# A change to a kernel

A Trainium2 kernel in raw Bass. Each change is traced through the code before it is run; then its result is given, and at the end why.

## The inputs

The reference program's inputs, by name, type and shape:

~~~text
L0_attn_x: float32 [4, 1024, 128]
L0_attn_wq: float32 [128, 32]
L0_attn_bq: float32 [32]
L0_attn_wqc: float32 [32, 0]
L0_attn_bqc: float32 [0]
L0_attn_wqr: float32 [128, 128]
L0_attn_bqr: float32 [128]
L0_attn_wkv: float32 [128, 32]
L0_attn_bkv: float32 [32]
L0_attn_wkr: float32 [128, 128]
L0_attn_bkr: float32 [128]
L0_attn_wkc: float32 [32, 0]
L0_attn_bkc: float32 [0]
L0_attn_wv: float32 [32, 128]
L0_attn_bv: float32 [128]
L0_attn_wo: float32 [128, 128]
L0_attn_bo: float32 [128]
L0_ffn_ln_scale: float32 [128]
L0_ffn_ln_bias: float32 [128]
L0_ffn_gate_w: float32 [8, 128]
L0_ffn_Wg: float32 [8, 128, 256]
L0_ffn_Wu: float32 [8, 128, 256]
L0_ffn_Wd: float32 [8, 256, 128]
L0_ffn_sWg: float32 [128, 256]
L0_ffn_sWu: float32 [128, 256]
L0_ffn_sWd: float32 [256, 128]
~~~

## The kernel

This version passes the check below. Parts that the changes do not touch are left out, as marked.

~~~python
from contextlib import ExitStack
import numpy as np
import concourse.bass as bass
from concourse import mybir
F32 = mybir.dt.float32
F32R = mybir.dt.float32r
BF16 = mybir.dt.bfloat16
I32 = mybir.dt.int32
ALU = mybir.AluOpType
ACT = mybir.ActivationFunctionType
AX_X = mybir.AxisListType.X
P = 128
B, S, E = 4, 1024, 128
H, HD = 16, 8
DC = 32
NE, INTER = 8, 256
# ... lines 17 to 19 left out
CT = 512
NT = CT // P
CHUNKS = B * S // CT
PAIRS = CHUNKS // 2
GH = 4
NG = H // GH
G = B * NG
# ... lines 27 to 32 left out
DMA = 16
TOKENS = B * S
PICKS = 2 * TOKENS
REGION = TOKENS + P
TILES = PICKS // P + NE
SPARE = NE * REGION
SLOTS = SPARE + NE * P
XW = P + 2
COL_W, COL_ID = P, P + 1
# ... lines 42 to 46 left out
def wait(eng, sem, value):
    if not isinstance(value, int) or value > 0:
        eng.wait_ge(sem, value)
# ... lines 50 to 63 left out
STEPS = [
# ... lines 65 to 75 left out
NS = len(STEPS)
# ... lines 77 to 105 left out
    slots, at = [[] for _ in range(GH * NS)], 0
    for i, item in enumerate(seq):
        at = max(at, i * (GH * NS - 1) // max(N_ITEMS, len(seq)))
# ... lines 109 to 128 left out
def units():
    seq = []
    for c in range(CHUNKS):
        if c >= 4:
            seq += [("tile", 2 * (c - 4) + i, 0) for i in range(2)]
# ... lines 134 to 139 stand in the diff
    first = UNITS.index(("tile", LEFT_P + 2, 0))
    plan = [[("sum", 0)], [("stats", 0)], [("shift", 0), ("sum", 1)], [("stats", 1)], [("shift", 1), ("sum", 2), ("row", 0)],
# ... lines 142 to 147 left out
def wide_order():
    order, n = [], 0
    for g in range(-1, G):
        for slot, items in enumerate(wide_items(g)):
            for kind, off, which in items:
                order.append((g, slot, kind, g + off, which, n))
# ... lines 154 to 159 stand in the diff
def used_after(kind, g, which):
    return next(n + 1 for _, _, k, gg, w, n in WIDE if (k, gg, w) == (kind, g, which))
def block_kernel(nc, x_d, wq_d, wqs_d, bq_d, wk_d, wks_d, bk_d, wkv_d, bkv_d, wv_d, bv_d, wo_d, bo_d,
# ... lines 163 to 166 left out
    xs_d = nc.dram_tensor("sorted_rows", (SLOTS, XW), F32, kind="Internal").ap()
    xm_d = nc.dram_tensor("x_mid", (CHUNKS, P, NT, E), F32, kind="Internal").ap()
    xf_d = nc.dram_tensor("xf_turned", (CHUNKS, P, CT), F32, kind="Internal").ap()
# ... lines 170 to 172 left out
    with ExitStack() as top:
        ps = top.enter_context(nc.psum_tensor("ps", [P, 8, CT], F32))
# ... lines 175 to 177 left out
        def sem(stack, name):
            return stack.enter_context(nc.semaphore(name))
        w_gu = sb(top, "w_gu", [P, NE + 1, 2 * INTER])
        w_hi = sb(top, "w_hi", [P, NE + 1, 2 * INTER], F32R)
        w_lo = sb(top, "w_lo", [P, NE + 1, 2 * INTER], F32R)
# ... lines 183 to 200 left out
        wide_used = sem(top, "wide_used")
# ... lines 202 to 207 left out
        late_in = sem(top, "late_in")
        ident_ok = sem(top, "ident_ok")
        passed_dve = sem(top, "passed_dve")
        LATE = 10
# ... lines 212 to 259 left out
        with ExitStack() as one:
# ... lines 261 to 278 left out
            rest = sb(one, "rest", [P, 2, 2, CT])
# ... lines 280 to 304 left out
            B_XT, B_C, B_V = 0, 5, 6
            block = one.enter_context(nc.Block())
            @block.sync
            def _(sp):
# ... lines 309 to 343 left out
            def _(pool):
# ... lines 345 to 387 left out
            def _(act):
# ... lines 389 to 431 left out
            def _(dve):
# ... lines 433 to 475 left out
            def _(pe):
# ... lines 477 to 515 left out
        xfT = sb(top, "rows_turned", [P, 2, CT])
        xs_early = sb(top, "rows", [P, 2, 2, NT, XW])
# ... lines 518 to 533 left out
        earlier = sb(top, "earlier", [P, P], BF16)
# ... lines 535 to 545 left out
        down_in = sem(top, "down_in")
# ... lines 547 to 556 left out
        at_kept = sem(top, "at_kept")
        projected = sem(top, "projected")
# ... lines 559 to 562 left out
        normed = [sem(top, f"normed{k}") for k in range(2)]
        mid_ok = sem(top, "mid_ok3")
        mid_out = [sem(top, f"mid_out{p}") for p in range(2)]
        xf_out = [sem(top, f"xf_out{p}") for p in range(2)]
# ... lines 567 to 829 left out
        with ExitStack() as two:
# ... lines 831 to 837 left out
            hi_ok = sem(two, "hi_ok")
            lo_ok = sem(two, "lo_ok")
# ... lines 840 to 846 left out
            pv_done = sem(two, "pv_done")
# ... lines 848 to 851 left out
            TILE_RING = 9
            BATCH = 8
            q_words = q_space[:].rearrange("p r h s -> p (r h s)").bitcast(F32)
            k_words = k_space[:].rearrange("p r h s -> p (r h s)").bitcast(F32)
# ... lines 856 to 861 stand in the diff
            xt = x_words[:, 0:TILE_RING * 2 * XW].rearrange("p (r i w) -> p r i w", r=TILE_RING, w=XW)
            yt = x_words[:, TILE_RING * 2 * XW:TILE_RING * 2 * (XW + E)].rearrange("p (r i e) -> p r i e", r=TILE_RING, e=E)
            places = [x_words[:, TILE_RING * 2 * (XW + E) + 2 * CT * c:TILE_RING * 2 * (XW + E) + 2 * CT * (c + 1)] for c in range(3)]
            places += [k_words[:, 8 * CT:10 * CT]] + [x_words[:, 2 * CT * c:2 * CT * (c + 1)] for c in range(CHUNKS - OUT_FIRST)]
            y_in = [a.rearrange("p (k t e) -> p k t e", k=2, e=E) for a in places]
            empty = sb(two, "empty", [P, XW])
            x_hi = sb(two, "rows_hi", [P, 2, CT], F32R)
            x_lo = sb(two, "rows_lo", [P, 2, CT], F32R)
# ... lines 870 to 897 left out
            x_hi_ok = sem(two, "x_hi_ok")
            x_lo_ok = sem(two, "x_lo_ok")
            xf_back = [sem(two, f"xf_back{i}") for i in range(2)]
# ... lines 901 to 904 left out
            normed2 = sem(two, "normed2")
# ... lines 906 to 911 stand in the diff
            first_table = sem(two, "first_table")
            late_table = sem(two, "late_table")
            held_ok = sem(two, "held_ok")
            empty_ok = sem(two, "empty_ok")
            pad_ok = sem(two, "pad_ok")
            padded = sem(two, "padded")
# ... lines 918 to 931 left out
            y_got = [sem(two, f"y_got{k}_{c}") for k in range(2) for c in range(CHUNKS)]
            z_ok = sem(two, "z_ok")
# ... lines 934 to 940 stand in the diff
            block = two.enter_context(nc.Block())
            def of_group(g):
                return [(p, *e) for p, e in enumerate(WIDE) if e[0] == g]
            def bank_of(p):
                return 2 * (p % 2)
            def y_sent_until(r, q):
                return DMA * 2 * (q // TILE_RING + 1)
            def get_y(eng, c, k):
                rows = slice(TOKENS * k + CT * c, TOKENS * k + CT * (c + 1))
                eng.dma_start(y_in[c][:, k], y_d[rows].rearrange("(t p) e -> p t e", p=P)).then_inc(y_got[CHUNKS * k + c], DMA)
# ... lines 951 to 955 left out
            def gated_by(eng, u):
# ... lines 957 to 959 left out
                else:
                    eng.wait_ge(sh_hu, 2 * n + i + 1)
            def read_by(eng, u):
                kind, n, _ = UNITS[u]
                if kind == "tile":
                    eng.wait_ge(h_turned, n + 1)
                else:
                    eng.wait_ge(sh_down, n + 1)
            def kept_before(eng, u):
                for kind, n, i in reversed(UNITS[:u]):
                    if kind == "tile":
                        return eng.wait_ge(y_kept, 2 * n + 2)
                    if i == 1:
                        return eng.wait_ge(sh_kept, n + 1)
# ... lines 974 to 976 left out
            def _(sp):
                def load(g):
                    wait(sp, pv_done, NS * (g - RING + 1))
# ... lines 980 to 985 left out
                sp.wait_ge(wide_used, used_after("neg", 0, 0))
                place_neg(0)
                for dst, src in ((wo[:], wo_d), (bo_all[:], bo_d.partition_broadcast(P)), (gate[:], gate_d),
                                 (cols[:, 4:5], lns_d), (cols[:, 5:6], lnb_d), (tab[:], tab_d.partition_broadcast(P)),
                                 (w_gu[:, 0:NE, 0:INTER], wg_d.rearrange("e h i -> h e i")),
# ... lines 991 to 998 stand in the diff
                        for c in (2 * q, 2 * q + 1):
                            load_chunk(sp, c)
                    if (r, slot) == (2, 8):
# ... lines 1002 to 1009 left out
                for g in range(G):
# ... lines 1011 to 1013 left out
                    for slot in range(GH * NS):
                        side(g, slot)
                        for p, _, at, kind, gg, which, n in items:
                            if at == slot and kind == "neg":
                                sp.wait_ge(wide_used, n + 1)
# ... lines 1019 to 1039 stand in the diff
                    r = q % TILE_RING
                    if q >= TILE_RING:
                        sp.wait_ge(y_sent[r], y_sent_until(r, q - TILE_RING))
                    for i in range(2):
                        at = sp.snap(regs[2 * q + i - lo], min_val=0, max_val=SLOTS - P)
                        sp.dma_start(xt[:, r, i], xs_d[bass.ds(at, P), :]).then_inc(xt_in[r], DMA)
# ... lines 1046 to 1048 left out
                sp.wait_ge(pv_done, NS * G)
# ... lines 1050 to 1060 left out
                for e in range(NE):
                    at = sp.snap(regs[e], min_val=0, max_val=SPARE - P)
                    sp.dma_start(xs_d[bass.ds(at, P), :], empty[:]).then_inc(padded, DMA)
# ... lines 1064 to 1067 left out
                sp.wait_ge(padded, DMA * (NE + 1))
# ... lines 1069 to 1078 left out
                sp.wait_ge(x_lo_ok, A)
# ... lines 1080 to 1094 left out
            def _(pool):
                def split_neg(g):
# ... lines 1097 to 1099 left out
                    nc.gpsimd.tensor_scalar(n[0], m, -1.0, None, ALU.mult).then_inc(split, 1)
                    pool.wait_ge(split, 5 * g + 1)
                    nc.gpsimd.tensor_tensor(left[:], m, n[0], ALU.add).then_inc(split, 1)
                    pool.wait_ge(split, 5 * g + 2)
                    nc.gpsimd.tensor_scalar(n[1], left[:], -1.0, None, ALU.mult).then_inc(split, 1)
                    pool.wait_ge(split, 5 * g + 3)
                    nc.gpsimd.tensor_tensor(left[:], left[:], n[1], ALU.add).then_inc(split, 1)
                    pool.wait_ge(split, 5 * g + 4)
                    nc.gpsimd.tensor_scalar(n[2], left[:], -1.0, None, ALU.mult).then_inc(split, 1)
# ... lines 1109 to 1116 stand in the diff
                    if q >= 0 and r == 2 and s == 4:
                        root(pool, 1, 2 * q)
# ... lines 1119 to 1130 left out
                nc.gpsimd.memset(empty[:], 0.0).then_inc(empty_ok, 1)
                pool.wait_ge(empty_ok, 1)
                nc.gpsimd.iota(empty[:, COL_ID:COL_ID + 1], [[0, 1]], base=PICKS, channel_multiplier=1,
                               allow_small_or_imprecise_dtypes=True).then_inc(empty_ok, 1)
                for g in range(G):
                    for s in range(NS):
                        if DIAGS[s]:
                            pool.wait_ge(exp_ok, GH * NS * g + GH * (s + 1))
# ... lines 1139 to 1157 left out
                for k in range(2):
                    for c in (A, Z):
# ... lines 1160 to 1166 stand in the diff
                    if 0 <= lo < 2 * PAIR_T:
                        rows_sent(LAST, lo, min(each_time, 2 * PAIR_T - lo))
# ... lines 1169 to 1173 left out
            def _(act):
                def keep_out(g, half):
                    act.wait_ge(pv_done, NS * g + (HALF0, NS)[half])
                    if g > 0:
                        act.wait_ge(wide_used, used_after("out", g - 1, half))
                    act.activation(oT[:, half], ps[:, B_O], ACT.Copy).then_inc(oT_ok, 1)
                def rows_of(c):
                    return xf_in[:, c] if c < A else xfT[:, c % 2]
                def x_high(c):
                    if c < A:
                        act.wait_ge(xf_back[c > 1], DMA * (2, CHUNKS - 4)[c > 1])
                    else:
# ... lines 1186 to 1193 stand in the diff
                        if at == slot and kind in ("turn", "project", "xf"):
                            for i in range(2):
                                keep = {"turn": keep_at, "project": keep_proj, "xf": keep_xf}[kind]
                                keep(act, 2 * q + i, bank_of(p) + i)
                    for i in range(2):
                        c, t = 2 * q + i, slot - 24 - 6 * i
                        if r == 1 and 0 <= t < NT:
                            normalize(act, 0, c, at_rows(c), at_rows(c), [t])
                        if r == 2 and 0 <= t < NT:
# ... lines 1203 to 1210 stand in the diff
                        wait(act, pv_done, NS * g + s - PTN + 1)
                        for hh in range(GH):
                            n = GH * NS * g + GH * s + hh
                            act.wait_ge(score_ready, n + 1)
                            act.activation(expT[:, (NS * g + s) % PTN, hh, 0:width], ps[:, B_S + n % S_RING, 0:width],
                                           ACT.Exp, scale=SCALE).then_inc(exp_ok, 1)
# ... lines 1217 to 1221 left out
                def silu(u, c, i):
                    act.wait_ge(sh_gate, 2 * c + i + 1)
                    act.activation(gs[:, u % 2], ps[:, slot_bank(u)], ACT.Silu).then_inc(sh_silu, 1)
                def keep_shared(c):
                    act.wait_ge(sh_down, c + 1)
                    act.activation(shared[:, c].rearrange("p t e -> p (t e)"), ps[:, B_Y], ACT.Copy).then_inc(sh_kept, 1)
                def norm_proj(c):
                    normalize(act, 0, c, ps[:, B_PROJ[c % 2]].rearrange("p (t e) -> p t e", e=E), at_rows(c), range(NT))
                def keep_hi(q):
                    act.wait_ge(xt_turned, q + 1)
                    wait(act, gu_ok, 2 * (q - 1))
                    act.activation(t_hi[:, q % 2], ps[:, B_XT, 0:2 * P], ACT.Copy).then_inc(t_hi_ok, 1)
# ... lines 1234 to 1238 left out
                def keep_y(q):
# ... lines 1240 to 1242 left out
                    for i in range(2):
                        act.activation(yt[:, q % TILE_RING, i], ps[:, B_Y, P * i:P * (i + 1)], ACT.Copy,
                                       scale=xt[:, q % TILE_RING, i, COL_W:COL_W + 1]).then_inc(y_kept, 1)
                def chain(u):
                    if u == 2:
                        norm_proj(A)
                    if u == 3:
                        norm_proj(Z)
                    if u == 5:
                        norm_rows(act, A, range(NT))
                    if u == 6:
                        norm_rows(act, Z, range(NT))
                    if u == 7:
                        keep_xf(act, A, B_ONE)
                    if u == 8:
                        keep_xf(act, Z, B_ONE)
                    if u == 10:
                        exps(act, LAST)
                def out_norm(c):
                    wait(act, yo_ok, c - 1)
# ... lines 1263 to 1267 left out
                def keep_hT(q):
                    act.wait_ge(h_turned, q + 1)
                    act.wait_ge(y_made, q - 1)
# ... lines 1271 to 1277 stand in the diff
                        tile_silu(u, n)
                        if n + 2 < NP:
                            keep_hi(n + 2)
                    else:
# ... lines 1282 to 1299 stand in the diff
                    out_norm(c)
            @block.vector
            def _(dve):
                v.memset(ps[:, B_O, :], 0.0).then_inc(zeroed, 1)
                def join(g, n):
# ... lines 1305 to 1308 left out
                    dve.wait_ge(wide_used, n + 1)
# ... lines 1310 to 1320 left out
                def first_tiles(bank):
# ... lines 1322 to 1326 left out
                    v.tensor_tensor(over[:, :, 0:full], ps[0:1, bank, 0:NE].unsqueeze(2).to_broadcast([1, NE, full]),
                                    edge.unsqueeze(1).to_broadcast([1, NE, full]), ALU.is_ge).then_inc(first_table, 1)
# ... lines 1329 to 1358 left out
                    v.tensor_scalar(row_at[:, 0:FIRST_T], tl[:, 3], float(P), None, ALU.mult).then_inc(first_table, 1)
                    v.tensor_tensor(used[:, 2, 0:NE], used[:, 0, 0:NE], used[:, 1, 0:NE], ALU.subtract).then_inc(first_table, 1)
                def item(p, kind, g, which, n):
# ... lines 1362 to 1373 left out
                    elif kind == "max":
                        dve.wait_ge(wide_ready, n + 1)
                        if which == 0:
                            wait(dve, split, 5 * (g - 1))
# ... lines 1378 to 1380 left out
                    elif kind == "neg":
# ... lines 1382 to 1384 left out
                        v.tensor_copy(negT[:], psw[0:GH * 3 * QT, 2 * CT * odd:2 * CT * odd + P // 2]
                                      .bitcast(BF16)).then_inc(wide_used, 1)
                    elif kind == "out":
# ... lines 1388 to 1391 left out
                        dve.wait_ge(recip_ok, 2 * g + which + 1)
                        cols_of = slice(GH * HD * (g % NG), GH * HD * (g % NG + 1))
# ... lines 1394 to 1399 stand in the diff
                        return
# ... lines 1401 to 1417 left out
                    if at == (2, 20):
# ... lines 1419 to 1424 stand in the diff
                    if at == (3, routes[1]):
# ... lines 1426 to 1430 left out
                for p, e in enumerate(WIDE):
# ... lines 1432 to 1454 stand in the diff
                    for k in range(2):
                        dve.wait_ge(y_got[CHUNKS * k + c], DMA)
                        wait(dve, z_ok, (2 * c + 1) * k)
                        v.tensor_tensor(shared[:, c], shared[:, c], y_in[c][:, k], ALU.add).then_inc(z_ok, 1)
                def out_row(c):
                    dve.wait_ge(normed2, c + 1)
                    dve.wait_ge(mid_back, DMA * CHUNKS)
                    wait(dve, y_out[c % 2], DMA * (c // 2))
                    v.tensor_tensor(yo[:, c % 2], yn[:, c % 2], x_mid[:, c], ALU.add).then_inc(yo_ok, 1)
# ... lines 1464 to 1474 left out
                def out_shift(c):
                    dve.wait_ge(rstd2_ok, c + 1)
                    v.scalar_tensor_tensor(nb2[:, c], mv2[:, c, :, 0], -1.0, rstd2[:, c], ALU.mult, ALU.mult).then_inc(shifted2, 1)
                def gated(u, c, i):
                    dve.wait_ge(sh_up, 2 * c + i + 1)
                    dve.wait_ge(sh_silu, 2 * c + i + 1)
                    if u >= 2:
                        read_by(dve, u - 2)
                    v.tensor_tensor(hu[:, u % 2], gs[:, u % 2], ps[:, slot_bank(u) + 1], ALU.mult).then_inc(sh_hu, 1)
# ... lines 1484 to 1486 left out
                def keep_lo(q):
                    dve.wait_ge(t_hi_ok, q + 1)
                    v.tensor_tensor(t_lo[:, q % 2], ps[:, B_XT, 0:2 * P], t_hi[:, q % 2], ALU.subtract).then_inc(t_lo_ok, 1)
# ... lines 1490 to 1509 left out
                def late_tiles(part):
# ... lines 1511 to 1549 left out
                    if part == 2:
# ... lines 1551 to 1564 left out
                        v.scalar_tensor_tensor(row_at[:, FIRST_T:], tl2[:, 2], row0[:, 0:1], tab[0:1, T_DUMP:T_DUMP + LATE_T],
                                               ALU.add, ALU.add).then_inc(late_table, 1)
                def chain(u):
                    if u == 1:
                        rows_stats(A)
                    if u == 2:
                        shift(dve, 0, A)
                        rows_stats(Z)
                    if u == 3:
                        shift(dve, 0, Z)
                        add_mid(dve, A)
                    if u == 4:
                        mid_stats(dve, A)
                        add_mid(dve, Z)
                    if u == 5:
                        shift(dve, 1, A)
                        mid_stats(dve, Z)
                    if u == 6:
                        shift(dve, 1, Z)
                        row_var_of(dve, LAST)
                    if u == 10:
                        scaled(dve, A, B_ONE)
                        scaled(dve, Z, B_ONE)
                        route1(dve, LAST)
                    if u == 11:
                        route2_a(dve, LAST)
                    if u == 12:
                        route2_b(dve, LAST)
                    if u == 13:
                        route2_c(dve, LAST)
                    if u == 14:
                        route2_d(dve, LAST)
                    if u == 16:
                        route3(dve, LAST, B_ONE)
                    if u == 17:
                        late_tiles(0)
                    if u == 18:
# ... lines 1602 to 1608 stand in the diff
                        keep_hT(UNITS[u - 1][1])
                    if kind == "tile":
# ... lines 1611 to 1613 left out
                    else:
                        gated(u, n, i)
                        if i == 0 and n + 1 < CHUNKS:
# ... lines 1617 to 1623 stand in the diff
                out_sum(3)
                out_stats(3)
# ... lines 1626 to 1639 left out
            def _(pe):
                def reuse(p):
                    _, _, kind, g, _, n = WIDE[p - 2]
                    if n is not None:
                        pe.wait_ge(wide_used, n + 1)
                    elif kind == "turn":
                        pe.wait_ge(at_kept, 2 * g + 2)
# ... lines 1647 to 1652 left out
                    elif kind == "logits1":
                        pe.wait_ge(lg_ok, 2 * g + 2)
                    elif kind == "ranks":
# ... lines 1656 to 1664 stand in the diff
                    if kind == "turn":
                        for i in range(2):
                            turn_at(pe, 2 * g + i, bank_of(p) + i)
# ... lines 1668 to 1673 left out
                    elif kind == "logits0":
                        logits(pe, 2 * g, bank_of(p))
                    elif kind == "logits1":
# ... lines 1677 to 1682 stand in the diff
                                         stop=True).then_inc(base_ok, 1)
                    elif kind == "count":
# ... lines 1685 to 1696 left out
                    else:
                        pe.wait_ge(oT_ok, 2 * g + which + 1)
# ... lines 1699 to 1702 left out
                def product(g, s, part):
                    half, segs = STEPS[s]
                    first, end = s in (0, HALF0), s in (HALF0 - 1, NS - 1)
                    if part == 0:
                        pe.wait_ge(exp_ok, GH * NS * g + GH * (s + 1))
                        if DIAGS[s]:
                            pe.wait_ge(masked, NDIAG * g + DIAG_UNTIL[s])
                        if first:
                            wait(pe, oT_ok, 2 * g + half)
# ... lines 1712 to 1721 left out
                    if part == (len(pieces) > 1):
                        last.then_inc(pv_done, 1)
# ... lines 1724 to 1732 left out
                for g in range(G):
                    items = of_group(g)
                    for s in range(NS):
                        for hh in range(GH):
# ... lines 1737 to 1739 left out
                            wait(pe, exp_ok, n - S_RING + 1)
                            for kt, q0, m, col in STEPS[s][1]:
                                last = nc.tensor.matmul(ps[:, B_S + n % S_RING, col:col + m],
                                                        head_rows(kr, g, hh, slice(kt * P, (kt + 1) * P)),
                                                        head_rows(qr, g, hh, slice(q0, q0 + m)), start=True, stop=True)
                            last.then_inc(score_ready, 1)
# ... lines 1746 to 1773 stand in the diff
                        for i in range(2):
                            last = nc.tensor.matmul(ps[:, B_Y, t * P:(t + 1) * P], hu[:, (u - 1 + i) % 2, t * P:(t + 1) * P],
                                                    w_gu[:, NE, P * i:P * (i + 1)], start=i == 0, stop=i == 1)
                    last.then_inc(sh_down, 1)
                def expert_at(k):
# ... lines 1779 to 1786 stand in the diff
                    last.then_inc(xt_turned, 1)
                def tile_gate_up(u, q, i):
# ... lines 1789 to 1794 left out
                    nc.tensor.matmul(out, hi, wide_hi[:, bass.ds(at, 2 * INTER)], start=True, stop=False)
                    nc.tensor.matmul(out, hi, wide_lo[:, bass.ds(at, 2 * INTER)], start=False, stop=False)
# ... lines 1797 to 1802 stand in the diff
                                                   identf[:])
# ... lines 1804 to 1814 left out
                def chain(u):
                    if u == 0:
                        item(len(WIDE), *WIDE[-1][2:])
# ... lines 1818 to 1823 stand in the diff
                    if u == 8:
                        pe.wait_ge(xfT_ok, A + 1)
                        turn_xf(pe, Z, B_ONE)
                    if u == 9:
                        pe.wait_ge(xfT_ok, Z + 1)
                        logits(pe, A, B_ONE)
                        logits(pe, Z, B_ONE)
                    if u == 15:
                        pe.wait_ge(lg_ok, CHUNKS)
# ... lines 1833 to 1839 stand in the diff
                            if n == 0:
                                pe.wait_ge(first_table, 11)
# ... lines 1842 to 1844 left out
                            pe.load(regs[lo:lo + BATCH], w_at[0:1, 2 * n:2 * n + BATCH])
# ... lines 1846 to 1852 stand in the diff
                                product(G - 1, step, part)
                        turn_at(pe, A, B_ROWS[0])
                    if tile_before(u):
                        turn_h(u - 1, before[1])
                    if kind == "tile":
# ... lines 1858 to 1875 stand in the diff
             (e[None, :] <= e[:, None]).reshape(-1), k, P * k)
# ... lines 1877 to 1907 left out
~~~

## The check

Each version is built for the chip and then run in the instruction-level simulator with its race detector on. The run must end, and the outputs must be finite and agree with the reference within bounds. A version can fail by a data race, a semaphore race, a deadlock, NaN or inf, wrong values, a read of memory that it has not written, or a refusal by the build. The simulator fills memory that was never written with NaN and refuses most reads of bytes that still belong to an earlier tile.

## Change 1, to the kernel above

~~~diff
--- before.py
+++ after.py
@@ -134,6 +134,10 @@
         seq += [("half", c, i) for i in range(2)]
     return seq + [("tile", q, 0) for q in range(8, NP)]
 UNITS = units()
+AHEAD_C = 2
+FIRST_U = 2 * AHEAD_C
+AHEAD = {5: ("half", 0, 0), 8: ("half", 0, 1), 18: ("down", 0, 0), 20: ("half", 1, 0), 26: ("half", 1, 1), 33: ("down", 1, 0)}
+SPLIT = {1: (0, 1), 2: (2, 3), 3: (4, 5), 8: (6, 7), 12: (8,)}
 LEFT_P = NP - 8
 OUT_FIRST = 4
 def out_parts():
@@ -154,6 +158,8 @@
                 n += 1
             for kind, q in side_items(g, slot):
                 order.append((g, slot, kind, q, 0, None))
+            if g == G - 1 and slot in AHEAD:
+                order.append((g, slot, *AHEAD[slot], None))
     order.append((G, 0, "out", G - 1, 1, n))
     return order
 WIDE = wide_order()
@@ -856,6 +862,7 @@
             x_mid = q_words[:, 0:CHUNKS * CT].rearrange("p (c t e) -> p c t e", c=CHUNKS, e=E)
             shared = sb(two, "shared", [P, CHUNKS, NT, E])
             gs, hu, hT = (k_words[:, at:at + 2 * CT].rearrange("p (i n) -> p i n", i=2) for at in (0, 2 * CT, 10 * CT))
+            tanhs = k_words[:, 10 * CT:12 * CT].rearrange("p (i n) -> p i n", i=2)
             xf_in = k_words[:, 4 * CT:10 * CT].rearrange("p (c n) -> p c n", n=CT)
             yn, yo = (k_words[:, (4 + 2 * i) * CT:(6 + 2 * i) * CT].rearrange("p (r t e) -> p r t e", r=2, e=E) for i in range(2))
             x_words = expT[:].rearrange("p r h n -> p (r h n)")
@@ -906,6 +913,7 @@
             sh_gate = sem(two, "sh_gate")
             sh_up = sem(two, "sh_up")
             sh_silu = sem(two, "sh_silu")
+            sh_mid = sem(two, "sh_mid")
             sh_hu = sem(two, "sh_hu")
             sh_down = sem(two, "sh_down")
             sh_kept = sem(two, "sh_kept")
@@ -934,7 +942,7 @@
             yo_ok = sem(two, "yo_ok")
             y_out = [sem(two, f"y_out{p}") for p in range(2)]
             B_XT, B_ONE, B_Y, B_HT = 0, 1, 6, 7
-            B_ROWS, B_PROJ = (B_Y, B_HT), (B_ONE, B_XT)
+            B_ROWS, B_PROJ = (B_Y, B_HT), (B_ONE, B_HT)
             MORE_AT = 2 * PAIR_T * NE
             LAST = PAIRS - 1
             A, Z = CHUNKS - 2, CHUNKS - 1
@@ -991,8 +999,23 @@
                                  (w_gu[:, 0:NE, INTER:], wu_d.rearrange("e h i -> h e i")),
                                  (w_gu[:, NE, 0:INTER], swg_d), (w_gu[:, NE, INTER:], swu_d)):
                     sp.dma_start(dst, src).then_inc(late_in, DMA)
+                def get_turned(c):
+                    sp.wait_ge(xf_out[c % 2], DMA * (c // 2 + 1))
+                    sp.dma_start(xf_in[:, c], xf_d[c]).then_inc(xf_back[c > 1], DMA)
                 def side(g, slot):
                     q, r = side_pair(g), g % NG
+                    if (g, slot) == (1, 24):
+                        sp.wait_ge(empty_ok, 2)
+                        sp.dma_start(xs_d[SPARE:].rearrange("(n p) w -> p n w", p=P),
+                                     empty[:].unsqueeze(1).to_broadcast([P, NE, XW])).then_inc(padded, DMA)
+                    if g == G - 3 and slot in (8, 26):
+                        rows = slice(P * (slot > 8), P * (slot > 8) + P)
+                        sp.wait_ge(lo_ok, NE + 1)
+                        sp.dma_start(w_gu[:, 0:NE, rows], wd_d[:, rows, :].rearrange("e k h -> k e h")).then_inc(down_in, DMA)
+                        sp.dma_start(w_gu[:, NE, rows], swd_d[rows, :]).then_inc(down_in, DMA)
+                    if g == G - 2 and slot in (12, 16, 20, 24):
+                        sp.wait_ge(pv_done, NS * (G - 2))
+                        get_turned((slot - 12) // 4)
                     if q < 0:
                         return
                     if (r, slot) == (0, 24):
@@ -1019,21 +1042,12 @@
                                 place_neg(gg)
                 load_chunk(sp, A)
                 load_chunk(sp, Z)
-                sp.wait_ge(lo_ok, 2)
-                for i in range(2):
-                    rows = slice(P * i, P * (i + 1))
-                    sp.dma_start(w_gu[:, 0:NE, rows], wd_d[:, rows, :].rearrange("e k h -> k e h")).then_inc(down_in, DMA)
-                    sp.dma_start(w_gu[:, NE, rows], swd_d[rows, :]).then_inc(down_in, DMA)
                 def get_mid(c):
                     sp.wait_ge(mid_out[c % 2], DMA * (c // 2 + 1))
                     sp.dma_start(x_mid[:, c], xm_d[c]).then_inc(mid_back, DMA)
                 sp.wait_ge(pv_done, NS * (G - 1))
-                for c in range(CHUNKS - 2):
-                    sp.wait_ge(xf_out[c % 2], DMA * (c // 2 + 1))
-                    sp.dma_start(xf_in[:, c], xf_d[c]).then_inc(xf_back[c > 1], DMA)
-                sp.wait_ge(empty_ok, 2)
-                sp.dma_start(xs_d[SPARE:].rearrange("(n p) w -> p n w", p=P),
-                             empty[:].unsqueeze(1).to_broadcast([P, NE, XW])).then_inc(padded, DMA)
+                for c in range(CHUNKS - 4, CHUNKS - 2):
+                    get_turned(c)
                 regs = [sp.alloc_register(f"row{i}") for i in range(FIRST_T)]
                 PADS_AT, HALF = 13, LATE_T // 2
                 def load_tile(q, lo):
@@ -1109,8 +1123,14 @@
                 def rows_sent(q, first, n):
                     for i in range(first, first + n):
                         scatter(pool, q, i // PAIR_T, i % PAIR_T)
+                def low_weights(e):
+                    pool.wait_ge(hi_ok, e + 1)
+                    nc.gpsimd.tensor_tensor(w_lo[:, e], w_gu[:, e], w_hi[:, e], ALU.subtract).then_inc(lo_ok, 1)
                 def side(g, s):
                     q, r = side_pair(g), g % NG
+                    for at, e in zip((4, 6), SPLIT.get(g, ())):
+                        if s == at:
+                            low_weights(e)
                     if q >= 0 and r == 1 and s == 4:
                         root(pool, 0, 2 * q)
                         root(pool, 0, 2 * q + 1)
@@ -1160,7 +1180,7 @@
                         root(pool, k, c)
                 row_ids(pool, LAST)
                 row_scale(pool, LAST)
-                first, each_time = 4, 3
+                first, each_time = 5, 4
                 for q in range(NP):
                     send_rows(q)
                     lo = each_time * (q - first)
@@ -1186,8 +1206,19 @@
                         act.wait_ge(xfT_ok, c + 1)
                     wait(act, sh_up, 2 * (c - 1))
                     act.activation(x_hi[:, c % 2], rows_of(c), ACT.Copy).then_inc(x_hi_ok, 1)
+                def high_weights(e):
+                    if e == 0:
+                        act.wait_ge(late_in, DMA * LATE)
+                    act.activation(w_hi[:, e], w_gu[:, e], ACT.Copy).then_inc(hi_ok, 1)
+                def tanh(p, c, i):
+                    act.wait_ge(sh_gate, 2 * c + i + 1)
+                    wait(act, sh_hu, 2 * (c - 1) + i + 1)
+                    act.activation(tanhs[:, i], ps[:, bank_of(p)], ACT.Tanh, scale=0.5).then_inc(sh_silu, 1)
                 def side(g, slot):
                     q, r = side_pair(g), g % NG
+                    for at, e in zip((8, 18), SPLIT.get(g, ())):
+                        if slot == at:
+                            high_weights(e)
                     if q < 0:
                         return
                     for p, _, at, kind, _, _, _ in of_group(g):
@@ -1203,8 +1234,12 @@
                             norm_rows(act, c, [t])
                     if (r, slot) == (3, 4 if q == LAST - 1 else 12):
                         exps(act, q)
+                    if g == G - 1:
+                        for p, _, at, kind, c, i, _ in of_group(g):
+                            if kind == "half" and slot == at + 1:
+                                tanh(p, c, i)
                     if (g, slot) == (G - 1, 36):
-                        x_high(0)
+                        x_high(AHEAD_C)
                 for g in range(G):
                     for s in range(NS):
                         width = sum(n for _, _, n, _ in STEPS[s][1])
@@ -1271,7 +1306,7 @@
                     act.activation(hT[:, q % 2], ps[:, B_HT], ACT.Copy).then_inc(hT_ok, 1)
                 keep_out(G - 1, 1)
                 keep_at(act, A, B_ROWS[0])
-                for u, (kind, n, i) in enumerate(UNITS):
+                for u, (kind, n, i) in list(enumerate(UNITS))[FIRST_U:]:
                     if kind == "tile":
                         if n > LEFT_P + 1:
                             keep_hT(n - 1)
@@ -1282,18 +1317,18 @@
                         silu(u, n, i)
                         if i == 0 and n + 1 < CHUNKS:
                             x_high(n + 1)
-                    if u == 0:
+                    if u == FIRST_U:
                         keep_at(act, Z, B_ROWS[1])
                     if u in (BEFORE_TILES - 1, BEFORE_TILES):
                         keep_hi(u - BEFORE_TILES + 1)
                     if tile_before(u):
                         keep_y(UNITS[u - 1][1])
-                    elif u > 0 and UNITS[u - 1][2] == 1:
+                    elif u > FIRST_U and UNITS[u - 1][2] == 1:
                         keep_shared(UNITS[u - 1][1])
                     if u == LAST_TILE:
                         keep_hT(n)
                         keep_y(n)
-                    chain(u)
+                    chain(u - FIRST_U)
                     if u in NORM_AT:
                         out_norm(NORM_AT[u])
                 for c in range(2, CHUNKS):
@@ -1394,6 +1429,24 @@
                         v.tensor_tensor(at_rows(2 * (g // NG) + which)[:, :, cols_of].rearrange("p t (h d) -> p t h d", d=HD),
                                         o[:, :, :, 0:HD], r.unsqueeze(3).to_broadcast([P, NT, GH, HD]),
                                         ALU.mult).then_inc(wide_used, 1)
+                def x_low(c):
+                    dve.wait_ge(x_hi_ok, c + 1)
+                    v.tensor_tensor(x_lo[:, c % 2], xf_in[:, c] if c < A else xfT[:, c % 2], x_hi[:, c % 2],
+                                    ALU.subtract).then_inc(x_lo_ok, 1)
+                def rows_ahead(c):
+                    dve.wait_ge(xf_back[0], DMA * 2)
+                    v.tensor_copy(x_hi[:, c % 2], xf_in[:, c]).then_inc(x_hi_ok, 1)
+                    x_low(c)
+                def gated_ahead(p, c, i):
+                    dve.wait_ge(sh_up, 2 * c + i + 1)
+                    dve.wait_ge(sh_silu, 2 * c + i + 1)
+                    v.scalar_tensor_tensor(tanhs[:, i], tanhs[:, i], 1.0, ps[:, bank_of(p)], ALU.add, ALU.mult).then_inc(sh_mid, 1)
+                    dve.wait_ge(sh_mid, 2 * c + i + 1)
+                    wait(dve, sh_down, c)
+                    v.scalar_tensor_tensor(hu[:, i], tanhs[:, i], 0.5, ps[:, bank_of(p) + 1], ALU.mult, ALU.mult).then_inc(sh_hu, 1)
+                def keep_ahead(p, c):
+                    dve.wait_ge(sh_down, c + 1)
+                    v.tensor_copy(shared[:, c].rearrange("p t e -> p (t e)"), ps[:, bank_of(p)]).then_inc(sh_kept, 1)
                 def side(g, slot):
                     q, at = side_pair(g), (g % NG, slot)
                     if q < 0:
@@ -1419,6 +1472,14 @@
                         shift(dve, 1, 2 * q)
                         shift(dve, 1, 2 * q + 1)
                         row_var_of(dve, q)
+                    if g == G - 2 and slot in (36, 38):
+                        rows_ahead((slot - 36) // 2)
+                    if g == G - 1:
+                        for p, _, there, kind, c, i, _ in of_group(g):
+                            if kind == "half" and slot == there + 2:
+                                gated_ahead(p, c, i)
+                            if kind == "down" and slot == there + 3:
+                                keep_ahead(p, c)
                     routes = (5, 6, 8, 10) if q == LAST - 1 else (15, 17, 20, 22)
                     if at == (3, routes[0]):
                         route2_a(dve, q)
@@ -1432,23 +1493,13 @@
                     if e[0] == -1 and e[5] >= IN_ONE:
                         item(p, *e[2:])
                 for g in range(G):
-                    if g == G - 1:
-                        dve.wait_ge(late_in, DMA * LATE)
-                        for i, es in enumerate((slice(0, 5), slice(5, NE + 1))):
-                            v.tensor_copy(w_hi[:, es], w_gu[:, es]).then_inc(hi_ok, 1)
-                            dve.wait_ge(hi_ok, i + 1)
-                            v.tensor_tensor(w_lo[:, es], w_gu[:, es], w_hi[:, es], ALU.subtract).then_inc(lo_ok, 1)
                     items = of_group(g)
                     for slot in range(GH * NS):
                         side(g, slot)
                         for p, _, at, *rest in items:
                             if at == slot:
                                 item(p, *rest)
-                def x_low(c):
-                    dve.wait_ge(x_hi_ok, c + 1)
-                    v.tensor_tensor(x_lo[:, c % 2], xf_in[:, c] if c < A else xfT[:, c % 2], x_hi[:, c % 2],
-                                    ALU.subtract).then_inc(x_lo_ok, 1)
-                x_low(0)
+                x_low(AHEAD_C)
                 item(len(WIDE), *WIDE[-1][2:])
                 def out_sum(c):
                     dve.wait_ge(sh_kept, c + 1)
@@ -1602,7 +1653,7 @@
                         late_tiles(1)
                     if u == 19:
                         late_tiles(2)
-                for u, (kind, n, i) in enumerate(UNITS):
+                for u, (kind, n, i) in list(enumerate(UNITS))[FIRST_U:]:
                     if kind == "tile":
                         destination(n)
                     if tile_before(u) and UNITS[u - 1][1] <= LEFT_P:
@@ -1617,7 +1668,7 @@
                             x_low(n + 1)
                     if u in (BEFORE_TILES - 1, BEFORE_TILES):
                         keep_lo(u - BEFORE_TILES + 1)
-                    chain(u)
+                    chain(u - FIRST_U)
                     for what, c in OUT_PARTS.get(u, ()):
                         {"sum": out_sum, "stats": out_stats, "shift": out_shift, "row": out_row}[what](c)
                 out_shift(2)
@@ -1656,9 +1707,29 @@
                         pe.wait_ge(rt, RT * g + R1 + R2 + 1)
                     elif kind == "base":
                         pe.wait_ge(base_ok, 2)
+                    elif kind == "half":
+                        pe.wait_ge(sh_hu, 2 * g + WIDE[p - 2][4] + 1)
+                    elif kind == "down":
+                        pe.wait_ge(sh_kept, g + 1)
                     elif kind == "count":
                         pe.wait_ge(first_table, 1)
                         pe.wait_ge(held_ok, 1)
+                def three_passes(out, cols_i, c):
+                    nc.tensor.matmul(out, w_hi[:, NE, cols_i], x_hi[:, c % 2], start=True, stop=False)
+                    nc.tensor.matmul(out, w_lo[:, NE, cols_i], x_hi[:, c % 2], start=False, stop=False)
+                    return nc.tensor.matmul(out, w_hi[:, NE, cols_i], x_lo[:, c % 2], start=False, stop=True)
+                def up_ahead(p, c, i):
+                    three_passes(ps[:, bank_of(p) + 1], slice(INTER + P * i, INTER + P * (i + 1)), c).then_inc(sh_up, 1)
+                def down_ahead(p, c, part):
+                    if part == 0:
+                        pe.wait_ge(down_in, DMA * 4)
+                        pe.wait_ge(sh_hu, 2 * c + 2)
+                    for t in range(2 * part, 2 * part + 2):
+                        for i in range(2):
+                            last = nc.tensor.matmul(ps[:, bank_of(p), t * P:(t + 1) * P], hu[:, i, t * P:(t + 1) * P],
+                                                    w_gu[:, NE, P * i:P * (i + 1)], start=i == 0, stop=i == 1)
+                    if part == 1:
+                        last.then_inc(sh_down, 1)
                 def item(p, kind, g, which, n):
                     odd = p % 2
                     reuse(p)
@@ -1677,6 +1748,12 @@
                         logits(pe, 2 * g + 1, bank_of(p))
                     elif kind == "ranks":
                         ranks(pe, g, bank_of(p))
+                    elif kind == "half":
+                        pe.wait_ge(x_lo_ok, g + 1)
+                        pe.wait_ge(lo_ok, NE + 1)
+                        three_passes(ps[:, bank_of(p)], slice(P * which, P * (which + 1)), g).then_inc(sh_gate, 1)
+                    elif kind == "down":
+                        down_ahead(p, g, 0)
                     elif kind == "base":
                         pe.wait_ge(set_up, 8)
                         nc.tensor.matmul(ps[:, bank_of(p), 0:NE], lnb_all[:], gate[:], start=True,
@@ -1746,28 +1823,26 @@
                             for p, _, at, *rest in items:
                                 if at == GH * s + hh:
                                     item(p, *rest)
+                                if at == GH * s + hh - 1 and rest[0] == "half":
+                                    up_ahead(p, rest[1], rest[2])
+                                if at == GH * s + hh - 1 and rest[0] == "down":
+                                    down_ahead(p, rest[1], 1)
                             if hh % 2:
                                 product_behind(g, s, hh // 2)
                 regs = [pe.alloc_register(f"w{i}") for i in range(2 * BATCH)]
                 wide_hi = w_hi[:].rearrange("p e n -> p (e n)")
                 wide_lo = w_lo[:].rearrange("p e n -> p (e n)")
                 wide_down = w_gu[:].rearrange("p e n -> p (e n)")
-                def three_passes(out, cols_i, c):
-                    nc.tensor.matmul(out, w_hi[:, NE, cols_i], x_hi[:, c % 2], start=True, stop=False)
-                    nc.tensor.matmul(out, w_lo[:, NE, cols_i], x_hi[:, c % 2], start=False, stop=False)
-                    return nc.tensor.matmul(out, w_hi[:, NE, cols_i], x_lo[:, c % 2], start=False, stop=True)
                 def shared_gate(u, c, i):
                     pe.wait_ge(x_lo_ok, c + 1)
-                    if u >= 2:
+                    if u == FIRST_U:
+                        pe.wait_ge(sh_hu, 2 * AHEAD_C)
+                    else:
                         gated_by(pe, u - 2)
-                    elif u == 0:
-                        pe.wait_ge(wide_used, used_after("out", G - 2, 1))
                     three_passes(ps[:, slot_bank(u)], slice(P * i, P * (i + 1)), c).then_inc(sh_gate, 1)
                 def shared_up(u, c, i):
                     three_passes(ps[:, slot_bank(u) + 1], slice(INTER + P * i, INTER + P * (i + 1)), c).then_inc(sh_up, 1)
                 def shared_down(u, c):
-                    if c == 0:
-                        pe.wait_ge(down_in, DMA * 4)
                     pe.wait_ge(sh_hu, 2 * c + 2)
                     kept_before(pe, u)
                     for t in range(NT):
@@ -1779,8 +1854,6 @@
                     return pe.snap(regs[k % (2 * BATCH)], min_val=0, max_val=(NE - 1) * 2 * INTER)
                 def turn_rows(q):
                     pe.wait_ge(xt_in[q % TILE_RING], DMA * 2 * (q // TILE_RING + 1))
-                    if q == 0:
-                        pe.wait_ge(normed[0], CHUNKS)
                     wait(pe, t_lo_ok, q)
                     for i in range(2):
                         last = nc.tensor.transpose(ps[:, B_XT, P * i:P * (i + 1)], xt[:, q % TILE_RING, i, 0:E], identf[:])
@@ -1797,6 +1870,8 @@
                     nc.tensor.matmul(out, lo, wide_hi[:, bass.ds(at, 2 * INTER)], start=False, stop=True).then_inc(gu_ok, 1)
                 def turn_h(u, q):
                     pe.wait_ge(h_ok, q + 1)
+                    if q == 0:
+                        pe.wait_ge(normed[0], CHUNKS)
                     wait(pe, hT_ok, q)
                     for i in range(4):
                         last = nc.tensor.transpose(ps[:, B_HT, P * i:P * (i + 1)], hu[:, u % 2, P * i:P * (i + 1)],
@@ -1818,6 +1893,7 @@
                         project(pe, A, B_PROJ[0])
                         turn_at(pe, Z, B_ROWS[1])
                     if u == 1:
+                        pe.wait_ge(at_kept, Z + 1)
                         project(pe, Z, B_PROJ[1])
                     if u == 7:
                         turn_xf(pe, A, B_ONE)
@@ -1833,7 +1909,7 @@
                         ranks(pe, LAST, B_ONE)
                         nc.tensor.matmul(ps[:, B_ONE, MORE_AT:MORE_AT + NE], ones_b[:], seen[:, PAIRS], start=True,
                                          stop=True).then_inc(counted, 1)
-                for u, (kind, n, i) in enumerate(UNITS):
+                for u, (kind, n, i) in list(enumerate(UNITS))[FIRST_U:]:
                     before = UNITS[u - 1]
                     if kind == "tile":
                         if 2 * n % BATCH == 0:
@@ -1846,7 +1922,7 @@
                         tile_gate_up(u, n, 0)
                     else:
                         shared_gate(u, n, i)
-                    if u == 0:
+                    if u == FIRST_U:
                         shared_up(u, n, i)
                         for step in range(NS - LAG, NS):
                             for part in range(2):
@@ -1858,18 +1934,18 @@
                         tile_gate_up(u, n, 1)
                         if n + 2 < NP:
                             turn_rows(n + 2)
-                    elif u > 0:
+                    elif u > FIRST_U:
                         shared_up(u, n, i)
                     if u in (BEFORE_TILES - 1, BEFORE_TILES):
                         turn_rows(u - BEFORE_TILES + 1)
                     if tile_before(u):
                         tile_down(u - 1, before[1])
-                    elif u > 0 and before[2] == 1:
+                    elif u > FIRST_U and before[2] == 1:
                         shared_down(u - 1, before[1])
                     if u == LAST_TILE:
                         turn_h(u, n)
                         tile_down(u, n)
-                    chain(u)
+                    chain(u - FIRST_U)
 def route_tables():
     e, k = np.arange(NE), np.arange(TILES)
     parts = (np.tile(NE - e, PAIR_T), np.tile(REGION * e, PAIR_T), P * np.arange(TOKENS // P),
~~~

### Trace

**Step 1. The diff, hunk by hunk.**
- `units`: `AHEAD_C`, `FIRST_U = 4`, `AHEAD` (six items in group G-1), `SPLIT` (nine weight slices).
- `wide_order`: appends `AHEAD` items to `WIDE`, which shifts the parity used by `bank_of`.
- `tanhs` is a view of `k_words` at 10*CT to 12*CT. A semaphore `sh_mid` is added.
- `B_PROJ` becomes banks 1 and 7.
- sync: spare padding at (1, 24), `down_in` loads at g = G-3, `get_turned(0..3)` at g = G-2, chunks 4 and 5 after the groups.
- gpsimd: `low_weights`; `first, each_time = 5, 4`. scalar: `high_weights`, `tanh`, `x_high(AHEAD_C)`, unit loop from 4.
- vector: `rows_ahead`, `gated_ahead`, `keep_ahead`; the old weight split is removed.
- tensor: items "half" and "down", `up_ahead`, `down_ahead`, moved waits on `normed[0]` and `at_kept`.

**Step 2. Weight split.** G = 4*4 = 16. `SPLIT` gives e = 0,1 at g=1, 2,3 at g=2, 4,5 at g=3, 6,7 at g=8, 8 at g=12. `high_weights(0)` waits `late_in` for 10 DMAs; the list has wo, bo_all, gate, two cols, tab and four w_gu, which is 10. Pool's `pool.wait_ge(hi_ok, e + 1)` orders each subtraction, and all nine `hi_ok` come from one engine. The w_gu overwrite at g = 13 waits `lo_ok` 9, which implies every read of w_gu by both engines. PE waits `lo_ok, NE + 1` in "half". This closes.

**Step 3. Padding.** The DMA at (1, 24) waits `empty_ok` 2, both Pool increments being issued before Pool's group loop. `padded` still totals 1 + NE completions. Closed by `sp.wait_ge(padded, DMA * (NE + 1))`.

**Step 4. Turned rows.** `get_turned(0..3)` writes `k_words` 4*CT to 8*CT after `pv_done` NS*14, when groups 0 to 13 are finished. Chunks 4 and 5 write 8*CT to 10*CT after NS*15. `xf_back[0]` gets 2 DMAs, matched by `DMA * 2` in `rows_ahead`; `xf_back[1]` gets chunks 2 to 5, four DMAs, matched by `DMA * (2, CHUNKS - 4)[1]`. The counts agree.

**Step 5. What the K ring implies.** `k_words` is a view of `k_space`, a ring over groups: `wait(sp, pv_done, NS * (g - RING + 1))` in `load(g)` shows slot reuse at distance RING. The value of RING is in left-out lines. The printed views reach exactly 12*CT words. Waiting for group 13 before 4*CT to 8*CT, and for group 14 before 8*CT to 10*CT, fits slots of 4*CT words: group 13 in slot 1, group 14 in slot 2. With RING = 3 the ring is 12*CT and group 15 lies in slot 0, words 0 to 4*CT. RING = 4 would put it past 12*CT. The layout favours three: rows loaded early lie at 4*CT and up, while `gs` and `hu`, formerly written only after the last score matmul, lie at 0 to 4*CT.

**Step 6. tanhs.** `tanh` writes 10*CT to 12*CT in group 15, which is group 14's slot. It waits `sh_gate`, incremented by a PE matmul issued after all score matmuls of group 14; the Trainium skill's TensorE page states that matmuls start and complete in program order. Reads of group 14's K are therefore over. This closes.

**Step 7. Is `hu` free in group 15?** `hu` is `k_words` 2*CT to 4*CT. The new line `v.scalar_tensor_tensor(hu[:, i], tanhs[:, i], 0.5, ps[:, bank_of(p) + 1], ...)` runs at slots 7, 10, 22 and 28 of g = 15. Its waits are `sh_up`, `sh_silu`, `sh_mid` and `sh_down`; none says that group 15's scores are done. PE still issues `head_rows(kr, g, hh, slice(kt * P, (kt + 1) * P))` for g = 15 at every slot to GH*NS-1, and slot 36 exists. Under the three-slot ring those matmuls read from slot 0, words 0 to 4*CT, perhaps including the upper half that `hu` overwrites.
In the former code the first write to `hu` followed `sh_up` of unit 0, issued after all score matmuls, so any overlap was harmless. That order is what the move removes. The separate home for `tanhs`, in place of `gs`, fits slot 0 being live. Nothing orders this write against the later PE reads.

**Step 8. Arithmetic and operands.** (tanh(x/2)+1)*gate, then times 0.5 and up, equals silu(gate)*up. Each instruction has one PSUM input, which the Trainium skill's PSUM page allows. `tanh` and exp share a table set. GpSimd reads only SBUF in `low_weights`. Nothing wrong here.

**Step 9. x_hi and counts.** DVE gives `x_hi_ok` 1 and 2; act's third follows `tanh(1, 1)`, which waits `sh_gate` 4, hence `x_lo_ok` 2. The third increment is ordered. `x_high(2)` waits `sh_up` 2, so the reads of x_hi[:, 0] for chunk 0 are complete.

**Step 10. PSUM after the groups.** `project(pe, Z, B_PROJ[1])` now writes bank 7, guarded by `at_kept, Z + 1`; `turn_h` with q == 0 waits `normed[0], CHUNKS` before overwriting it. The old wait on `used_after("out", G - 2, 1)` is gone and replaced by `sh_hu` 4. Whether an "out" item is then the last on that bank pair depends on `wide_items`, which is left out. Six added items keep the parity of `len(WIDE)`. This stays open but is not relied on.

**Step 11. Progress.** For half (0,0) at slot 5: `rows_ahead` is at g=14 slots 36 and 38, PE gate at 5 and up at 6, act at 6, DVE at 7. The down items at 18/19 and 33/34 are kept at 21 and 36. `kept_before` for chunk 2 finds half (1,1) and waits `sh_kept` 2, given by `keep_ahead`. No cycle shows.

**Step 12. Weighing.** The leading fault is the early write of `hu` into the K slot of the group still scoring, an unordered write against PE reads on every schedule if the ring has three slots and those reads reach the upper half of the slot. Wrong scores would follow, but the detector meets the race first. One doubt is RING, which is not printed. The bank question of step 10 would also be a data race. The forecast is a data race.

Verdict before the run: it fails with a data race (chance of passing: 35 in 100).

### Result

The version passed the check. It also gave the right result on a Trainium2 chip.

## Why change 1 passed

A near version failed with a data race:

~~~text
PsumBankConflict: PSUM bank conflict (core 0): Activation READ(ps) and the earlier PE WRITE(ps) both use PSUM bank 7, partitions 0-31, and nothing orders them: the earlier instruction is PE instruction #3773 and engine Activation is only synchronized with PE instructions through #3766.
Prior Instruction I-12553 :  PE Matmult out=[dt.float32@ps_set+3584:[[4096, 128], [1, 512]]] in=[dt.float32r@bo2_set:[[128, 128], [0, 4], [1, 128]], dt.float32r@ones_r_set:[[128, 128], [1, 128]]] start_tensor_calc=True stop_tensor_calc=False tile_size=(128, 128) tile_position=(0, 0) 
[cut]
~~~

From that version to this one:

~~~diff
--- before.py
+++ after.py
@@ -1894,4 +1894,5 @@
                         turn_at(pe, Z, B_ROWS[1])
                     if u == 1:
+                        pe.wait_ge(at_kept, Z + 1)
                         project(pe, Z, B_PROJ[1])
                     if u == 7:
~~~

The riskiest spot is bank 7 at the tail. The change moves `B_PROJ` from `(B_ONE, B_XT)` to `(B_ONE, B_HT)`, so `project(pe, Z, B_PROJ[1])` now writes the bank that holds the turned rows, `B_ROWS[1]`. PE fills it in `turn_at(pe, Z, B_ROWS[1])`, and Activation empties it in `keep_at(act, Z, B_ROWS[1])`. The line `pe.wait_ge(at_kept, Z + 1)` makes PE hold the projection until chunk 7 has been copied out.

The near version lacks only that line. Its message names a PE matmul at `ps_set+3584`, which is 7*512, with operands `bo2_set` and `ones_r_set`: by the names, the projection's bias matmul. The Activation read is not named; it is likely `keep_at` for Z, since Activation is synchronized only through #3766 while the write is #3773.

The rule comes from the message and the PSUM page alike: two engines on one bank and quadrant must be ordered, whichever bytes they touch.

In the kernel before the change, the projection went to bank 0, so the two banks differed. The other new reuse of bank 7, `turn_h` at `q == 0`, waits for `normed[0], CHUNKS`, moved there from `turn_rows`.

The trace in hindsight. Step 7 went wrong. It rested on two things that are not printed: that RING is three, and that the score matmuls read the upper half of slot 0. A view's extent is only a lower bound on the ring's size. With slots of 4*CT words and RING = 4, group 12 holds 0 to 4*CT, 13 holds 4*CT to 8*CT, 14 holds 8*CT to 12*CT and 15 lies beyond. Every printed wait fits that as well: `NS * (G - 2)` before chunks 0 to 3, `NS * (G - 1)` before chunks 4 and 5, and `sh_gate`, which PE gives only after group 14's scores, before `tanhs` and `hu`. Step 5 named this case and dropped it on layout alone. RING is not printed; whatever it is, the clean run rules out the overlap that step 7 claimed. Step 12 then ranked that guess first.

Step 1 lists the wait on `at_kept` as moved; the diff removes no such wait and only adds this one. Step 10 did reach the deciding line and quoted `at_kept, Z + 1`, but never named the `keep_at` read that it protects. Its open question about the removed `used_after` wait was no fault in the run.

To carry over. When a change moves a matmul's output to another PSUM bank, list that bank's last readers on other engines and find the wait on PE that covers them before the first matmul of the new write. Do not infer a buffer's size from the furthest printed view of it.
